# A change to a kernel

A Trainium2 kernel in raw Bass. Each change is traced through the code before it is run; then its result is given, and at the end why.

## The inputs

From the reference program:

~~~python
kernel_name = 'mk_vit_tower_d2_tok_img768_r4_2e4bf3'
~~~

The reference program's inputs, by name, type and shape:

~~~text
x: float32 [16, 3, 96, 96]
L0_tok_ln1_g: float32 [768]
L0_tok_ln1_b: float32 [768]
L0_tok_W_lin: float32 [768, 192]
L0_tok_b_lin: float32 [192]
L0_tok_ln2_g: float32 [192]
L0_tok_ln2_b: float32 [192]
L0_tok_pos_embedding: float32 [1, 37, 192]
L0_tok_cls_token: float32 [1, 1, 192]
L0_attn_W_in: float32 [192, 768]
L0_attn_W_x: float32 [384, 128]
L0_attn_W_dt: float32 [384, 384]
L0_attn_b_dt: float32 [384]
L0_attn_A_log: float32 [64]
L0_attn_D: float32 [384]
L0_attn_W_out: float32 [384, 192]
L0_ffn_gate_weight: float32 [8, 192]
L0_ffn_w1: float32 [8, 192, 768]
L0_ffn_b1: float32 [8, 768]
L0_ffn_w2: float32 [8, 768, 192]
L0_ffn_b2: float32 [8, 192]
L1_attn_w_qkv: float32 [192, 576]
L1_attn_w_out: float32 [192, 192]
L1_attn_b_out: float32 [192]
L1_attn_ln_g: float32 [192]
L1_attn_ln_b: float32 [192]
L1_ffn_Wg: float32 [192, 8]
L1_ffn_W1: float32 [8, 192, 384]
L1_ffn_b1: float32 [8, 384]
L1_ffn_W2: float32 [8, 384, 192]
L1_ffn_b2: float32 [8, 192]
~~~

## The kernel

This version passes the check below. Parts that the changes do not touch are left out, as marked.

~~~python
from contextlib import ExitStack
import concourse.bass as bass
from concourse import mybir
ALU = mybir.AluOpType
ACT = mybir.ActivationFunctionType
F32 = mybir.dt.float32
FR = mybir.dt.float32r
BF16 = mybir.dt.bfloat16
I32 = mybir.dt.int32
AX_X = mybir.AxisListType.X
B, CH, IMG, PATCH = 16, 3, 96, 16
G = IMG // PATCH
N = G * G
T = N + 1
TOK = B * T
D = 192
P = 96
K = D // P
PD = CH * PATCH * PATCH
DI = 2 * D
KI = DI // P
NS = 64
E = 8
NH, HD = 12, 16
HG = 4
NG = NH // HG
EPS = 1e-5
BANK = 512
TT5 = 5
TPAD = TT5 * 128
HALVES = ((0, TOK // 2), (TOK // 2, TOK))
def halves(x):
    return x.rearrange("p (i f) -> p i f", i=2)
ROW_BLIN, ROW_LN2G, ROW_LN2B, ROW_BDT, ROW_D = 0, 2, 4, 6, 10
ROW_BOUT, ROW_LNG, ROW_LNB, ROW_GW, ROW_CLS, ROW_POS = 14, 16, 18, 20, 36, 38
NROWS = ROW_POS + 2 * T
# ... lines 37 to 42 left out
def layer_norm_pe(pe, s, x, sq, over, mean_ps, var_ps, pieces):
    for p, (a, b) in enumerate(pieces):
        for k in range(K):
            mm = pe.matmul(mean_ps[p][0:P, 0:b - a], over, x[:, k, a:b], start=(k == 0), stop=(k == K - 1))
        mm.then_inc(s["mean"], 1)
    for p, (a, b) in enumerate(pieces):
        pe.wait_ge(s["squared"], s["base"] + p + 1)
        for k in range(K):
            mm = pe.matmul(var_ps[p][0:P, 0:b - a], over, sq[:, k, a:b], start=(k == 0), stop=(k == K - 1))
        mm.then_inc(s["var"], 1)
def layer_norm_act(act, s, xc, sq, std, eps, var_ps, pieces):
    act.activation(s["first"][:, :], eps[:, :], ACT.Sqrt)
    for p, (a, b) in enumerate(pieces):
        act.wait_ge(s["centred"], s["base"] + p + 1)
        act.activation(sq[:, :, a:b], xc[:, :, a:b], ACT.Square).then_inc(s["squared"], 1)
    for p, (a, b) in enumerate(pieces):
        act.wait_ge(s["var"], s["base"] + p + 1)
        act.activation(std[:, a:b], var_ps[p][0:P, 0:b - a], ACT.Sqrt, bias=eps).then_inc(s["std"], 1)
def layer_norm_dve(dve, s, x, xc, std, out, mean_ps, pieces):
    for p, (a, b) in enumerate(pieces):
        dve.wait_ge(s["mean"], s["base"] + p + 1)
        dve.tensor_tensor(xc[:, :, a:b], x[:, :, a:b],
                          mean_ps[p][0:P, 0:b - a].unsqueeze(1).to_broadcast([P, K, b - a]),
                          ALU.subtract).then_inc(s["centred"], 1)
    for p, (a, b) in enumerate(pieces):
        dve.wait_ge(s["std"], s["base"] + p + 1)
        dve.reciprocal(std[:, a:b], std[:, a:b]).then_inc(s["rstd"], 1)
        dve.wait_ge(s["rstd"], s["base"] + p + 1)
        dve.tensor_tensor(out[:, :, a:b], xc[:, :, a:b],
                          std[:, a:b].unsqueeze(1).to_broadcast([P, K, b - a]),
                          ALU.mult).then_inc(s["out"], 1)
def build_tower(nc, A, out):
    with ExitStack() as whole:
        def sem(name):
            return whole.enter_context(nc.semaphore(name))
        def sb_in(ctx, tag=""):
            return lambda name, shape, dt=F32: ctx.enter_context(nc.sbuf_tensor(tag + name, shape, dt))
        sb = sb_in(whole)
        PS = whole.enter_context(nc.psum_tensor("PS", [128, 8 * BANK], F32))
        def bank(i, n=1):
            return PS[:, i * BANK:(i + n) * BANK]
        def pair(i):
            return halves(bank(i, 2))[:, :, 0:TOK // 2]
        h = sb("h", [P, K, TOK])
        ident = sb("ident", [128, 128])
        over = sb("over", [P, P])
        ones = sb("ones", [128, 128])
        eps = sb("eps", [128, 1])
        V = sb("V", [P, NROWS])
        VB = sb("VB", [128, NROWS_B])
        xn = sb("xn", [P, K, TPAD])
        xc = sb("xc", [P, K, TOK])
        sq = sb("sq", [P, K, TOK])
        std = sb("std", [P, TOK])
        norm = dict(layer_norm_sems(sem), first=sb("first_sqrt", [P, 1]))
        build_tokens(nc, A, sem, sb_in, bank, locals())
        build_scan_block(nc, A, sem, sb_in, bank, locals())
        build_moe(nc, A, sem, sb_in, bank, locals(), layer=0)
        build_attention(nc, A, sem, sb_in, bank, locals())
        build_moe(nc, A, sem, sb_in, bank, locals(), layer=1, out=out)
def build_tokens(nc, A, sem, sb_in, bank, g):
    h, ident, over, ones, eps, V, VB = (g[n] for n in ("h", "ident", "over", "ones", "eps", "V", "VB"))
    xc, sq, std = (g[n] for n in ("xc", "sq", "std"))
    NP = B * N
    pieces = ((0, NP // 2), (NP // 2, NP))
    with ExitStack() as ctx:
        sb = sb_in(ctx)
# ... lines 110 to 115 left out
        wl = sb("wl", [128, CH, 2, D])
# ... lines 117 to 143 left out
        x_v = A["x"].rearrange("b c (g p) w -> b g c (p w)", g=G)
        with nc.Block() as block:
            @block.sync
            def _(sp):
                for c in range(CH):
                    sp.dma_start(img[:, c, :, :, :].rearrange("q p n w -> q (p n w)"), x_v[:, :, c, :]).then_inc(s_img[c], 16)
            @block.gpsimd
            def _(pool):
                pool.memset(ident[:, :], 0.0).then_inc(s_const, 1)
                pool.memset(ones[:, :], 1.0).then_inc(s_const, 1)
                pool.memset(over[:, :], 1.0 / D).then_inc(s_const, 1)
                pool.memset(eps[:, :], EPS).then_inc(s_const, 1)
                pool.wait_ge(s_const, 4)
                pool.affine_select(out=ident[:, :], in_=ident[:, :], compare_op=ALU.not_equal, fill=1.0,
                                   base=0, pattern=[[-1, 128]], channel_multiplier=1).then_inc(s_ident, 1)
            @block.scalar
            def _(act):
                for name, row, n in (("L0_tok_b_lin", ROW_BLIN, 2), ("L0_tok_ln2_g", ROW_LN2G, 2),
# ... lines 162 to 164 left out
                    act.dma_start(rows[row:row + n, :], A[name].rearrange("(r p) -> r p", p=P)).then_inc(s_rows, 16)
                act.dma_start(rows[ROW_GW:ROW_GW + 2 * E, :],
                              A["L0_ffn_gate_weight"].rearrange("e (r p) -> (e r) p", p=P)).then_inc(s_rows, 16)
                act.dma_start(rows[ROW_CLS:ROW_CLS + 2, :],
                              A["L0_tok_cls_token"].rearrange("a b (r p) -> (a b r) p", p=P)).then_inc(s_rows, 16)
                act.dma_start(rows[ROW_POS:NROWS, :],
                              A["L0_tok_pos_embedding"].rearrange("a t (r p) -> (a t r) p", p=P)).then_inc(s_rows, 16)
                act.dma_start(rows_b[ROW_B0:ROW_B1, :],
                              A["L0_ffn_b1"].rearrange("e (r p) -> (e r) p", p=128)).then_inc(s_rows, 16)
                act.dma_start(rows_b[ROW_B1:NROWS_B, :],
                              A["L1_ffn_b1"].rearrange("e (r p) -> (e r) p", p=128)).then_inc(s_rows, 16)
                act.dma_start(rows_1[0:2, :], A["L0_tok_ln1_g"].rearrange("(r p) -> r p", r=2)).then_inc(s_rows1, 16)
                act.dma_start(rows_1[2:4, :], A["L0_tok_ln1_b"].rearrange("(r p) -> r p", r=2)).then_inc(s_rows1, 16)
# ... lines 178 to 204 left out
            def _(pe):
# ... lines 206 to 227 left out
                for m in range(K):
                    for p, (a, b) in enumerate(pieces):
                        for j in range(2 * CH):
                            mm = pe.matmul(bank(4 + 2 * m + p)[0:P, 0:b - a], wl[:, j // 2, j % 2, m * P:(m + 1) * P],
                                           xT[:, j, a:b], start=(j == 0), stop=(j == 2 * CH - 1))
                        mm.then_inc(s_lin, 1)
# ... lines 234 to 236 left out
            def _(dve):
# ... lines 238 to 248 left out
                for n in range(G):
                    dve.tensor_scalar(normed[:, n, :, :], flat[:, :, n, :], mv[:, n, 0:1], rstd1[:, n:n + 1],
                                      ALU.subtract, ALU.mult).then_inc(s_norm, 1)
# ... lines 252 to 266 left out
def build_scan_block(nc, A, sem, sb_in, bank, g):
    h, ident, over, ones, eps, V = (g[n] for n in ("h", "ident", "over", "ones", "eps", "V"))
    pair = g["pair"]
    xn, xc, sq, std = (g[n] for n in ("xn", "xc", "sq", "std"))
    GRP = P // 4
    COLS = GRP * T
    STEPS = DI // 2 // GRP
    ROWS = 2 * 3 * KI
    bc_d = nc.dram_tensor("bc_rows", [B, ROWS, P, T], BF16).ap()
    with ExitStack() as ctx:
        sb = sb_in(ctx)
# ... lines 278 to 287 left out
        with ExitStack() as ctx2:
# ... lines 289 to 323 left out
            with nc.Block() as block:
                @block.sync
                def _(sp):
                    sp.dma_start(w_in[:, :, :], A["L0_attn_W_in"].rearrange("(k p) d -> p k d", p=P)).then_inc(s_w, 16)
                    sp.dma_start(w_dt[:, :, :], A["L0_attn_W_dt"].rearrange("(k p) d -> p k d", p=P)).then_inc(s_w, 16)
                    wx = A["L0_attn_W_x"].rearrange("(k p) d -> p k d", p=P)
                    for u in range(2):
                        sp.dma_start(w_b[:, :, u, :], wx[:, :, 0:NS]).then_inc(s_w, 16)
                        sp.dma_start(w_c[:, :, u, :], wx[:, :, NS:2 * NS]).then_inc(s_w, 16)
                        sp.dma_start(a_neg[u * NS:(u + 1) * NS, :],
                                     A["L0_attn_A_log"].rearrange("(n a) -> n a", a=1)).then_inc(s_al, 16)
                    sp.dma_start(w_out[:, :, :], A["L0_attn_W_out"].rearrange("(k p) d -> p k d", p=P)).then_inc(s_wout, 16)
                @block.gpsimd
                def _(pool):
                    pool.memset(c_diag[:, :, :], 0.0).then_inc(s_cz, 1)
                    pool.memset(sel[:, :, :, :], 0.0).then_inc(s_selz, 1)
                    pool.wait_ge(s_selz, 1)
                    n = 0
                    for part in range(3):
                        for half in range(2):
                            sv = sel[:, :, :, half * NS:(half + 1) * NS]
                            pool.affine_select(out=sv, in_=sv, compare_op=ALU.not_equal, fill=1.0,
                                               base=-(part * KI + 2 * half), pattern=[[-3 * KI, 2], [-1, 2], [0, NS]],
                                               channel_multiplier=1).then_inc(s_sel, 1)
                            n += 1
                            pool.wait_ge(s_sel, n)
                    for m in range(KI):
                        pool.wait_ge(s_lo, m + 1)
                        pool.tensor_tensor(dt[:, m, :], e[:, m, :], dt[:, m, :], ALU.subtract).then_inc(s_cor, 1)
                    for m in range(KI):
                        for w in range(2):
                            pool.wait_ge(s_hi, 2 * m + w + 1)
                            pool.tensor_tensor(res[w][:, m, :], (dt, dtx)[w][:, m, :], parts[:, w, 0, m, :],
                                               ALU.subtract).then_inc(s_r1, 1)
                @block.tensor
                def _(pe):
                    layer_norm_pe(pe, L, h, sq, over[:, :], [bank(0), bank(1)], [bank(2), bank(3)], HALVES)
                    pe.wait_ge(s_w, 6 * 16)
                    def project(grp, lhs, rhs, kk, width):
                        if grp >= 4:
                            if grp - 4 <= 8:
                                pe.wait_ge(s_evd, grp - 3)
                            else:
                                pe.wait_ge(s_eva, grp - 12)
                        for p, (a, b) in enumerate(HALVES):
                            for k in range(kk):
                                mm = pe.matmul(bank(2 * (grp % 4) + p)[0:width, 0:b - a], lhs[:, k, :], rhs[:, k, a:b], start=(k == 0), stop=(k == kk - 1))
                        mm.then_inc(s_pj, 1)
                    pe.wait_ge(L["std"], L["base"] + 2)
                    for p, (a, b) in enumerate(HALVES):
                        pe.wait_ge(L["out"], L["base"] + p + 1)
                        for m in range(KI):
                            for k in range(K):
                                mm = pe.matmul(bank(2 * m + p)[0:P, 0:b - a], w_in[:, k, m * P:(m + 1) * P], xn[:, k, a:b],
                                               start=(k == 0), stop=(k == K - 1))
                            if p:
                                mm.then_inc(s_pj, 1)
                    pe.wait_ge(s_evd, KI)
                    for m in range(KI):
                        project(KI + m, w_dt[:, :, m * P:(m + 1) * P], xp, KI, P)
                    project(8, w_b[:, :, :, :].rearrange("p k u n -> p k (u n)"), xp, KI, 128)
                    project(9, w_c[:, :, :, :].rearrange("p k u n -> p k (u n)"), xp, KI, 128)
                    for m in range(KI):
                        project(10 + m, w_in[:, :, DI + m * P:DI + (m + 1) * P], xn, K, P)
                @block.scalar
                def _(act):
# ... lines 390 to 420 left out
                def _(dve):
# ... lines 422 to 500 left out
        with nc.Block() as block:
            @block.sync
            def _(sp):
                def store(b, slot):
                    sp.dma_start(bc_d[bass.ds(b, 1)].rearrange("a r p t -> p (a r) t"),
                                 parts[:, :, :, :, bass.ds(b * T, T)].rearrange("p w i k t -> p (w i k) t")
                                 ).then_inc(s_wr[slot], 16)
                def load(b, slot):
                    sp.dma_start(rows[:, slot, :], bc_d[bass.ds(b, 1)].rearrange("a r p t -> (a r) (p t)")
                                 ).then_inc(s_rd[slot], 16)
                store(0, 0)
                store(1, 1)
                for b in range(2):
                    sp.wait_ge(s_wr[b], 16)
                    load(b, b)
                    store(b + 2, b)
                with sp.Fori(1, B // 2 - 1) as i:
                    for slot in range(2):
                        sp.wait_ge(s_pdt, STEPS * (2 * i + slot - 1))
                        sp.wait_ge(s_wr[slot], 16 * (i + 1))
                        load(2 * i + slot, slot)
                        store(2 * i + slot + 2, slot)
                for b in range(B - 2, B):
                    sp.wait_ge(s_wr[b % 2], 16 * (b // 2 + 1))
                    sp.wait_ge(s_pdt, STEPS * (b - 1))
                    load(b, b % 2)
            @block.tensor
            def _(pe):
                def spread(out, w, c, slot, done):
                    at = (c % (STEPS // 2)) * COLS
                    for x0, x1 in ((0, BANK), (BANK, COLS)):
                        mm = pe.matmul(out[:, x0:x1], sel[:, w, c // (STEPS // 2), :],
# ... lines 533 to 541 left out
                def sums(slot, first, last):
                    for t in range(first, last):
                        mm = pe.matmul(bank(6 + slot)[0:2 * T, 0:DI // 2],
# ... lines 545 to 548 left out
                def turn_y(b, slot):
                    pe.wait_ge(s_yc, b + 1)
                    for c in range(2):
                        mm = pe.transpose(bank(6 + slot)[0:P, 256 + c * 2 * T:256 + (c + 1) * 2 * T],
                                          y_tok[:, slot, c * P:(c + 1) * P], ident[0:2 * T, 0:2 * T])
                    mm.then_inc(s_yt, 1)
                def project_out(p, images_done):
                    pe.wait_ge(s_gy, images_done)
                    a, b = HALVES[p]
                    for m in range(K):
                        for k in range(KI):
                            mm = pe.matmul(bank(2 * m + p)[0:P, 0:b - a], w_out[:, k, m * P:(m + 1) * P], yT[:, k, a:b],
# ... lines 561 to 593 left out
            def _(act):
# ... lines 595 to 637 left out
            def _(pool):
                def image(b, turn, slot, last=False):
                    pool.wait_ge(s_bb, b + 1)
                    for c in range(PST):
                        pool.wait_ge(s_xs, PST * b + c + 1)
                        wait_count(pool, s_sc, STEPS * b + c - 3)
                        pool.tensor_tensor(u_[:, c % 4, :].rearrange("p (f t) -> p f t", t=T),
                                           xs[:, c % 4, :].rearrange("p (f t) -> p f t", t=T),
                                           bb[:, slot, :].unsqueeze(1).to_broadcast([128, GRP, T]),
                                           ALU.mult).then_inc(s_u, 1)
                images(pool, image)
            @block.vector
            def _(dve):
# ... lines 651 to 689 left out
def build_attention(nc, A, sem, sb_in, bank, g):
    h, ident, over, ones, eps, V = (g[n] for n in ("h", "ident", "over", "ones", "eps", "V"))
    pair = g["pair"]
    xn, xc, sq, std = (g[n] for n in ("xn", "xc", "sq", "std"))
    STEPS = B // 2
    TQ = 64
    with ExitStack() as ctx:
        sb = sb_in(ctx)
# ... lines 698 to 736 left out
        with nc.Block() as block:
            @block.sync
            def _(sp):
                sp.wait_ge(s_z, 2)
                wqkv = A["L1_attn_w_qkv"].rearrange("(k p) (w h d) -> p w k h d", p=P, w=3, h=NH)
                for w in range(2):
                    for k in range(K):
                        sp.dma_start(wq[:, w, k, :, 0:HD], wqkv[:, w, k, :, :]).then_inc(s_w, 16)
                sp.dma_start(wv[:, :, :], A["L1_attn_w_qkv"].rearrange("(k p) d -> p k d", p=P)[:, :, 2 * D:3 * D]).then_inc(s_w, 16)
                wo_v = A["L1_attn_w_out"].rearrange("(g j i) d -> j i g d", g=NG, j=HG)
                for j in range(HG):
                    sp.dma_start(wo[32 * j:32 * j + HD, :, :], wo_v[j]).then_inc(s_w, 16)
            @block.gpsimd
            def _(pool):
                pool.memset(wq[:, :, :, :, :], 0.0).then_inc(s_z, 1)
                pool.memset(wo[:, :, :], 0.0).then_inc(s_z, 1)
                pool.memset(keys[:, :, :, :, :], 0.0).then_inc(s_z, 1)
                pool.memset(q[:, :, :, T:TQ], 0.0).then_inc(s_z, 1)
                pool.memset(v[:, :, :, HD:32], 0.0).then_inc(s_z, 1)
            @block.tensor
            def _(pe):
                def scores(r):
                    if r >= 1:
                        pe.wait_ge(s_sub, 2 * r)
                    for c in range(NG):
                        mm = pe.matmul(bank(c)[:, 0:HG * 2 * T],
                                       q[:, c, 2 * r:2 * r + 2, :].rearrange("p b t -> p (b t)"),
                                       keys[:, c, r, :, :].rearrange("p j t -> p (j t)"), start=True, stop=True)
                    mm.then_inc(s_s, 1)
# ... lines 766 to 769 left out
                for w in range(2):
                    for c in range(NG):
# ... lines 772 to 776 left out
                        for p, (a, b) in enumerate(HALVES):
                            for k in range(K):
                                mm = pe.matmul(bank(2 * (n % 4) + p)[:, 0:b - a],
                                               wq[:, w, k, HG * c:HG * c + HG, :].rearrange("p h d -> p (h d)"),
                                               xn[:, k, a:b], start=(k == 0), stop=(k == K - 1))
                        mm.then_inc(s_qk, 1)
# ... lines 783 to 785 left out
                for b in range(B):
                    if b >= 4:
                        pe.wait_ge(s_ve, b - 3)
                    for k in range(K):
                        mm = pe.matmul(bank(4 + b % 4)[0:T, 0:D], xn[:, k, b * T:(b + 1) * T], wv[:, k, :],
                                       start=(k == 0), stop=(k == K - 1))
                    mm.then_inc(s_v, 1)
# ... lines 793 to 800 left out
                def values(r):
# ... lines 802 to 804 left out
                    for c in range(NG):
                        for j in range(HG):
                            for u in range(2):
                                mm = pe.matmul(bank(7)[32 * j:32 * j + 32, (2 * c + u) * T:(2 * c + u + 1) * T],
                                               v[:, 2 * r + u, HG * c + j, :],
                                               pT[:, r % 2, HG * c + j, 64 * u:64 * u + T], start=True, stop=True)
                    mm.then_inc(s_o, 1)
# ... lines 812 to 819 left out
                for m in range(K):
                    for p, (a, b) in enumerate(HALVES):
                        for c in range(NG):
                            mm = pe.matmul(bank(4 + 2 * m + p)[0:P, 0:b - a], wo[:, c, m * P:(m + 1) * P], oT[:, c, a:b],
                                           start=(c == 0), stop=(c == NG - 1))
                        mm.then_inc(s_y, 1)
# ... lines 826 to 828 left out
            def _(act):
# ... lines 830 to 844 left out
                def copy_probs(r):
# ... lines 846 to 848 left out
                    act.copy(pT[:, r % 2, :, :].rearrange("p n q -> p (n q)"), bank(4, 3)[0:T, :]).then_inc(s_pe, 1)
# ... lines 850 to 872 left out
            def _(dve):
                layer_norm_dve(dve, L, h, xc, std, xn, [bank(0), bank(1)], HALVES)
                def shift(r):
                    for u in range(2):
                        at = slice(TQ * u, TQ * (u + 1))
                        sv = bank(0, NG)[at].rearrange("p (c f) -> p c f", c=NG)[:, :, 0:HG * 2 * T] \
                            .rearrange("p c (j w t) -> p c j w t", j=HG, w=2)[:, :, :, u, :]
                        pv = pr[at, r % 2, :].rearrange("p (c j t) -> p c j t", j=HG, c=NG)
                        mv = mx[at, r % 2, :].rearrange("p (c j) -> p c j", j=HG)
# ... lines 882 to 886 left out
                        dve.tensor_tensor(pv, sv, mv.unsqueeze(3).to_broadcast([TQ, NG, HG, T]), ALU.subtract).then_inc(s_sub, 1)
                def normalise(r):
# ... lines 889 to 895 left out
                    dve.tensor_tensor(pn, pn, sm[:, s, :].unsqueeze(2).to_broadcast([128, NH, T]), ALU.mult).then_inc(s_pr, 1)
# ... lines 897 to 902 left out
                for b in range(B):
                    dve.wait_ge(s_v, b + 1)
                    dve.tensor_copy(v[:, b, :, 0:HD], bank(4 + b % 4)[0:T, 0:D].rearrange("p (h d) -> p h d", d=HD)).then_inc(s_ve, 1)
# ... lines 906 to 916 left out
def build_moe(nc, A, sem, sb_in, bank, g, layer, out=None):
    h, ident, over, ones, eps, V, VB = (g[n] for n in ("h", "ident", "over", "ones", "eps", "V", "VB"))
    pair = g["pair"]
    xn, xc, sq, std = (g[n] for n in ("xn", "xc", "sq", "std"))
    tag = f"moe{layer}"
    H = (H0, H1)[layer]
    MC = H // 128
    row_b1 = (ROW_B0, ROW_B1)[layer]
    gelu = (ACT.Gelu_apprx_tanh, ACT.Gelu)[layer]
    W1, W2, b2_d = ((A["L0_ffn_w1"], A["L0_ffn_w2"], A["L0_ffn_b2"]),
                    (A["L1_ffn_W1"], A["L1_ffn_W2"], A["L1_ffn_b2"]))[layer]
    CAP = 2 * TOK
    LAST = TOK - 4 * 128
# ... lines 930 to 941 stand in the diff
        b2 = sb("b2", [E, D])
        gate = sb("gate", [128, TT5, E])
        gT = sb("gT", [E, TPAD])
# ... lines 945 to 948 left out
        s_w1 = [sem(f"{tag}_w1_{s}") for s in range(2)]
        s_w2 = [sem(f"{tag}_w2_{s}") for s in range(2)]
        s_b2 = sem(f"{tag}_b2")
        s_pad = sem(f"{tag}_padded")
        s_m1 = sem(f"{tag}_first_product")
        s_hid = sem(f"{tag}_hidden")
        s_hhi = sem(f"{tag}_hidden_hi")
# ... lines 956 to 961 stand in the diff
        s_xhi = sem(f"{tag}_stream_hi")
        s_xlo = sem(f"{tag}_stream_lo")
        s_m2 = sem(f"{tag}_second_product")
# ... lines 965 to 973 left out
        L = dict(g["norm"], base=(LN_MOE0, LN_MOE1)[layer])
        WAYS, ROUNDS = 8, 10
        if layer == 0:
# ... lines 977 to 984 left out
            eq = sb("eq", [E, TOK])
            pre = sb("pre", [E, TOK])
            ones_r = sb("ones_r", [E, TOK])
# ... lines 988 to 997 left out
        else:
# ... lines 999 to 1005 left out
            pr = [sb(f"pr_{n}", [128, TT5]) for n in range(2)]
            fin = sb("fin", [128, TT5, D])
        with nc.Block() as block:
# ... lines 1009 to 1015 stand in the diff
                    sp.dma_start(w_g[:, :, :], A["L1_ffn_Wg"].rearrange("(k p) e -> p k e", p=P)).then_inc(s_wg, 16)
                sp.dma_start(b2[:, :], b2_d).then_inc(s_b2, 16)
                for s in range(2):
                    load1(s, s)
                    load2(s, s)
                for s in range(2):
                    sp.wait_ge(s_sp1, s + 1)
                    load1(s + 2, s)
                with sp.Fori(1, E // 2 - 1) as i:
                    for s in range(2):
                        sp.wait_ge(s_sp2, 2 * i + s - 1)
                        load2(2 * i + s, s)
                        sp.wait_ge(s_sp1, 2 * i + s + 1)
                        load1(2 * i + s + 2, s)
                for e in range(E - 2, E):
                    sp.wait_ge(s_sp2, e - 1)
                    load2(e, e % 2)
                if layer == 1:
                    ov = out.rearrange("b t d -> (b t) d")
                    sp.wait_ge(s_fin, TT5 + TT5)
                    sp.dma_start(ov[0:512].rearrange("(i p) d -> p i d", p=128), fin[:, 0:4, :]).then_inc(s_o, 16)
                    sp.dma_start(ov[512:TOK], fin[0:LAST, 4, :]).then_inc(s_o, 16)
                    sp.wait_ge(s_o, 32)
            @block.gpsimd
            def _(pool):
                pool.memset(xn[:, :, TOK:TPAD], 0.0).then_inc(s_pad, 1)
# ... lines 1042 to 1048 left out
                if layer == 0:
# ... lines 1050 to 1054 left out
                    pool.memset(cnt[:, :], 0.0).then_inc(s_pad, 1)
                    pool.memset(gT[:, :], 0.0).then_inc(s_pad, 1)
                    pool.affine_select(out=tri[:, :], in_=ones[0:E, 0:E], compare_op=ALU.is_ge, fill=0.0,
                                       base=-1, pattern=[[1, E]], channel_multiplier=-1).then_inc(s_pad, 1)
# ... lines 1059 to 1070 stand in the diff
                            pool.wait_ge(s_m2, NB2 * (e - 1))
                        pool.wait_ge(s_hhi, MC * e + m + 1)
                        pool.tensor_tensor(hid_p[s][1][:, m, :], hid[(s * MC + m) % 2][:, :],
                                           hid_p[s][0][:, m, :].bitcast(F32), ALU.subtract).then_inc(s_hlo, 1)
# ... lines 1075 to 1079 left out
            n_pad = 12 + WAYS if layer == 0 else 6 + E
            @block.tensor
            def _(pe):
# ... lines 1083 to 1085 left out
                wg = w_g if layer == 1 else V[:, ROW_GW:ROW_GW + K * E].rearrange("p (e k) -> p k e", k=K)
                def logits():
                    if layer == 1:
                        pe.wait_ge(s_wg, 16)
                    for i in range(TT5):
                        for k in range(K):
                            mm = pe.matmul(bank(7)[:, i * E:(i + 1) * E], xn[:, k, i * 128:(i + 1) * 128], wg[:, k, :],
                                           start=(k == 0), stop=(k == K - 1))
                    mm.then_inc(s_lg, 1)
# ... lines 1095 to 1098 left out
                def product1(e, s, turn, opening=False, between=None):
                    pe.wait_ge(s_sp1, e + 1)
                    for m in range(MC):
# ... lines 1102 to 1114 stand in the diff
                def product2(e, s, turn, opening=False, between=None):
                    pe.wait_ge(s_sp2, e + 1)
                    pe.wait_ge(s_hlo, MC * (e + 1))
                    for j in range(NB2):
                        if not opening:
                            pe.wait_ge(s_acc, NB2 * e - NB2 + j + 1)
                        for i in range(2 * j, min(2 * j + 2, TT5)):
                            c = min(128, TOK - i * 128)
                            n = 0
                            for m in range(MC):
                                for hi, wi in PASSES:
                                    mm = pe.matmul(bank(4 + j)[0:c, (i % 2) * D:(i % 2 + 1) * D],
                                                   hid_p[s][hi][:, m, i * 128:i * 128 + c], w2_p[s][wi][:, m, :],
                                                   start=(n == 0), stop=(n == 3 * MC - 1))
                                    n += 1
                            if i == min(2 * j + 1, TT5 - 1):
                                mm.then_inc(s_m2, 1)
# ... lines 1132 to 1138 left out
                def offset():
                    pe.wait_ge(s_oi, 1)
                    pe.matmul(bank(7)[0:E, 80:81], tri[:, :], pre[:, TOK - 1:TOK], start=True, stop=True).then_inc(s_of, 1)
                def turn_gates():
                    pe.wait_ge(s_g, 1)
# ... lines 1144 to 1150 stand in the diff
                        step = steps.pop(0) if steps else None
                        if step:
                            step()
# ... lines 1154 to 1177 left out
                if layer == 0:
                    for m in range(K):
                        for i in range(TT5):
# ... lines 1181 to 1183 left out
                            mm = pe.matmul(o, acc[:, i, m * P:(m + 1) * P], ident[:, 0:n], start=False, stop=True)
                        mm.then_inc(s_fin, 1)
                else:
                    for i in range(TT5):
                        n = 128 if i < TT5 - 1 else LAST
                        pe.matmul(bank(i)[0:n, 0:D], gT[:, i * 128:i * 128 + n], b2[:, :], start=True, stop=False,
                                  skip_group_check=True)
                        for k in range(K):
                            mm = pe.matmul(bank(i)[0:n, k * P:(k + 1) * P], h[:, k, i * 128:i * 128 + n],
                                           ident[0:P, 0:P], start=False, stop=(k == K - 1), skip_group_check=True)
                        mm.then_inc(s_fin, 1)
# ... lines 1195 to 1207 stand in the diff
                else:
                    act.activation(pr[1][:, :], m1[:, :], ACT.Exp).then_inc(s_ex, 1)
                act.wait_ge(s_pad, n_pad)
                def expert(e, s, opening=False):
                    for m in range(MC):
                        q = (s * MC + m) % 2
                        act.wait_ge(s_m1, MC * e + m + 1)
                        if not (opening and e == 0 and m < 2):
                            act.wait_ge(s_hlo, MC * e + m - 1)
                        act.activation(hid[q][:, :].rearrange("p (i f) -> p i f", i=2),
                                       bank(2 * q, 2).rearrange("p (i f) -> p i f", i=2)[:, :, 0:TOK // 2], gelu,
                                       bias=VB[:, bass.ds(row_b1 + MC * e + m, 1)]).then_inc(s_hid, 1)
                        if m == 0 and not opening:
                            act.wait_ge(s_m2, NB2 * (e - 1))
                        act.wait_ge(s_hid, MC * e + m + 1)
                        act.copy(hid_p[s][0][:, m, :], hid[q][:, :]).then_inc(s_hhi, 1)
                expert(0, 0, opening=True)
                expert(1, 1, opening=True)
                with act.Fori(1, E // 2) as i:
                    for s in range(2):
                        expert(2 * i + s, s)
            @block.vector
            def _(dve):
                layer_norm_dve(dve, L, h, xc, std, xn, [bank(0), bank(1)], HALVES)
                chain = [0]
                def link(ins):
                    chain[0] += 1
                    ins.then_inc(s_ch, 1)
# ... lines 1236 to 1245 stand in the diff
                        link(dve.tensor_scalar(digits[:, n, :], digit[:, :], float(1 << 3 * (ROUNDS - 1 - n)), None, ALU.mult))
                dve.wait_ge(s_lg, 1)
                lg = bank(7)[:, 0:TT5 * E].rearrange("p (i e) -> p i e", e=E)
                if layer == 0:
                    link(dve.tensor_reduce(m1[:, :], lg, AX_X, ALU.max))
                    dve.tensor_tensor(sc[:, :, :], lg, over_e(m1[:, :]), ALU.subtract).then_inc(s_ei, 1)
# ... lines 1252 to 1259 left out
                    for n in range(ROUNDS):
                        c_f = cand[:, :].bitcast(F32)
                        link(dve.tensor_tensor(above[:, :, :],
                                               sc[:, :, :].rearrange("p i e -> p (i e)").unsqueeze(1).to_broadcast([128, WAYS, TT5 * E]),
                                               c_f.unsqueeze(2).to_broadcast([128, WAYS, TT5 * E]), ALU.is_ge))
                        with nc.allow_low_precision(reason="counts up to 40, summed in float32 and exact in bfloat16"):
                            dve.tensor_reduce(cnt[:, :], above[:, :, :], AX_X, ALU.add).then_inc(s_ct, 1)
                        if n == 0:
                            dve.wait_ge(s_sTp, 1)
                            link(dve.tensor_copy(scT[:, 0:TOK], bank(5, 2)[0:E, 0:TOK]))
# ... lines 1270 to 1276 left out
                    with nc.allow_low_precision(reason="counts up to 40, summed in float32 and exact in bfloat16"):
# ... lines 1278 to 1280 left out
                    link(dve.tensor_scalar(eq[:, :], scT[:, 0:TOK], thr[0:E, :], None, ALU.is_equal))
                    dve.tensor_tensor_scan(pre[:, :], ones_r[:, :], eq[:, :], 0.0, ALU.mult, ALU.add).then_inc(s_oi, 1)
                    dve.wait_ge(s_of, 1)
                    link(dve.tensor_tensor(lim[:, :], need[0:E, :], bank(7)[0:E, 80:81], ALU.subtract))
                    link(dve.scalar_tensor_tensor(eq[:, :], pre[:, :], lim[:, 0:1], eq[:, :], ALU.is_le, ALU.mult))
                    link(dve.scalar_tensor_tensor(pre[:, :], scT[:, 0:TOK], thr[0:E, :], eq[:, :], ALU.is_gt, ALU.add))
                    dve.tensor_tensor(gT[:, 0:TOK], pre[:, :], scT[:, 0:TOK], ALU.mult).then_inc(s_g, 1)
                    dve.wait_ge(s_gp, 1)
                    link(dve.tensor_copy(gate[:, :, :].rearrange("p i e -> p (i e)"), bank(7)[:, 128:128 + TT5 * E]))
                else:
# ... lines 1291 to 1299 left out
                    dve.tensor_tensor(m1[:, :], top[1][:, :], top[0][:, :], ALU.subtract).then_inc(s_ei, 1)
# ... lines 1301 to 1309 left out
                def accumulate(e, opening=False):
                    for j in range(NB2):
# ... lines 1312 to 1314 left out
                        for i in range(2 * j, min(2 * j + 2, TT5)):
                            c = min(128, TOK - i * 128)
                            o = bank(4 + j)[0:c, (i % 2) * D:(i % 2 + 1) * D]
                            gs = gate[0:c, i, bass.ds(e, 1)]
                            if opening:
                                a = dve.tensor_scalar(acc[0:c, i, :], o, gs, None, ALU.mult)
                            else:
# ... lines 1322 to 1333 stand in the diff
                    dve.tensor_copy(w2_p[s][0][:, :, :], w2[s][:, :, :]).then_inc(s_v2, 1)
                    dve.wait_ge(s_v2, e - 1)
                    dve.tensor_tensor(w2_p[s][1][:, :, :], w2[s][:, :, :], w2_p[s][0][:, :, :].bitcast(F32),
                                      ALU.subtract).then_inc(s_sp2, 1)
# ... lines 1338 to 1348 left out
                if layer == 0:
                    for m in range(K):
                        dve.wait_ge(s_fin, m + 1)
                        dve.tensor_tensor(h[:, m, :], h[:, m, :], bank(2 * m, 2)[0:P, 0:TOK], ALU.add)
                else:
                    for i in range(TT5):
                        n = 128 if i < TT5 - 1 else LAST
                        dve.wait_ge(s_fin, TT5)
                        dve.tensor_tensor(fin[0:n, i, :], acc[0:n, i, :], bank(i)[0:n, 0:D], ALU.add).then_inc(s_fin, 1)
# ... lines 1358 to 1363 left out
def kernel(**inputs):
# ... lines 1365 to 1368 left out
    arrays, aps = {}, {}
    for name in _INS:
        a = _np.ascontiguousarray(inputs[name])
        arrays[f"in_{name}"] = a
        aps[name] = nc.dram_tensor(f"in_{name}", a.shape, mybir.dt.from_np(a.dtype), kind="ExternalInput").ap()
    shape = (B, T, D)
    out = nc.dram_tensor("out_tokens", shape, F32, kind="ExternalOutput").ap()
    build_tower(nc, aps, out)
    r = _run(nc, [arrays], core_ids=[0])
    return r.results[0]["out_tokens"]
~~~

## The check

Each version is built for the chip and then run in the instruction-level simulator with its race detector on. The run must end, and the outputs must be finite and agree with the reference within bounds. A version can fail by a data race, a semaphore race, a deadlock, NaN or inf, wrong values, a read of memory that it has not written, or a refusal by the build. The simulator fills memory that was never written with NaN and refuses most reads of bytes that still belong to an earlier tile.

## Change 1, to the kernel above

~~~diff
--- before.py
+++ after.py
@@ -930,12 +930,17 @@
     NB2 = 3
     with ExitStack() as ctx:
         sb = sb_in(ctx, f"{tag}_")
-        w1 = [sb(f"w1_{s}", [P, K, H]) for s in range(2)]
+        w1 = [sb(f"w1_{s}", [128, 2, H]) for s in range(2)]
         w2 = [sb(f"w2_{s}", [128, MC, D]) for s in range(2)]
-        w1_p = [[sb(f"w1_{x}_{s}", [P, K, H], FR) for x in ("hi", "lo")] for s in range(2)]
+        w1_p = [[sb(f"w1_hi_{s}", [128, 2, H], FR),
+                 sb(f"w1_lo_{s}", [128, H], FR)] for s in range(2)]
         w2_p = [[sb(f"w2_{x}_{s}", [128, MC, D], FR) for x in ("hi", "lo")] for s in range(2)]
         hid_p = [[sb(f"hid_{x}_{s}", [128, MC, TOK], FR) for x in ("hi", "lo")] for s in range(2)]
-        xn_p = [sb(f"xn_{x}", [P, K, TOK], FR) for x in ("hi", "lo")]
+        x_hi = sb("x_hi", [128, 2, TOK], FR)
+        x_lo = sb("x_lo", [128, 2, TOK], FR)
+        x_k1 = [sb(f"x_k1_{x}", [P, TOK], FR) for x in ("hi", "lo")]
+        SHIFTS = ((0, 96, 0), (32, 0, 1), (64, 32, 1))
+        TWICE = ((32, 64, 1), (64, 96, 1))
         hid = [sb(f"hid_{s}", [128, TOK]) for s in range(2)]
         PASSES = ((0, 0), (0, 1), (1, 0))
         acc = sb("acc", [128, TT5, D])
@@ -956,6 +961,7 @@
         s_hlo = sem(f"{tag}_hidden_lo")
         s_sp1 = sem(f"{tag}_w1_split")
         s_sp2 = sem(f"{tag}_w2_split")
+        s_spa = sem(f"{tag}_w1_part_split")
         s_whi = sem(f"{tag}_weights_hi")
         s_v1 = sem(f"{tag}_w1_hi")
         s_v2 = sem(f"{tag}_w2_hi")
@@ -1009,7 +1015,10 @@
             @block.sync
             def _(sp):
                 def load1(e, s):
-                    sp.dma_start(w1[s][:, :, :], W1[bass.ds(e, 1)].rearrange("a (k p) d -> p (a k) d", p=P)).then_inc(s_w1[s], 16)
+                    sp.dma_start(w1[s][:, 0, :], W1[bass.ds(e, 1), 0:128, :].rearrange("a p d -> p (a d)")).then_inc(s_w1[s], 16)
+                    for at in (0, 64):
+                        sp.dma_start(w1[s][at:at + 64, 1, :],
+                                     W1[bass.ds(e, 1), 128:D, :].rearrange("a p d -> p (a d)")).then_inc(s_w1[s], 16)
                 def load2(e, s):
                     sp.dma_start(w2[s][:, :, :], W2[bass.ds(e, 1)].rearrange("a (m p) d -> p (a m) d", p=128)).then_inc(s_w2[s], 16)
                 if layer == 1:
@@ -1059,12 +1068,20 @@
                 else:
                     for e in range(E):
                         pool.memset(em[:, :, e:e + 1], float(e - E)).then_inc(s_pad, 1)
-                for n, (w, wp, s_l, s_done) in enumerate(((w1, w1_p, s_w1, s_sp1), (w2, w2_p, s_w2, s_sp2))):
-                    for s in range(2):
-                        pool.wait_ge(s_l[s], 16)
-                        pool.wait_ge(s_whi, 2 * n + s + 1)
-                        pool.tensor_tensor(wp[s][1][:, :, :], w[s][:, :, :], wp[s][0][:, :, :].bitcast(F32),
-                                           ALU.subtract).then_inc(s_done, 1)
+                for s in range(2):
+                    pool.wait_ge(s_w1[s], 48)
+                    pool.wait_ge(s_whi, s + 1)
+                    pool.tensor_tensor(w1_p[s][1][:, :], w1[s][:, 0, :], w1_p[s][0][:, 0, :].bitcast(F32),
+                                       ALU.subtract).then_inc(s_spa, 1)
+                    pool.wait_ge(s_spa, s + 1)
+                    up = w1_p[s][0][64:128, 1, :]
+                    pool.tensor_tensor(up, w1[s][64:128, 1, :], up.bitcast(F32), ALU.subtract).then_inc(s_sp1, 1)
+                    pool.wait_ge(s_sp1, s + 1)
+                for s in range(2):
+                    pool.wait_ge(s_w2[s], 16)
+                    pool.wait_ge(s_whi, 2 + s + 1)
+                    pool.tensor_tensor(w2_p[s][1][:, :, :], w2[s][:, :, :], w2_p[s][0][:, :, :].bitcast(F32),
+                                       ALU.subtract).then_inc(s_sp2, 1)
                 def expert(e, s, opening=False):
                     for m in range(MC):
                         if m == 0 and not opening:
@@ -1102,13 +1119,13 @@
                         if not (opening and e == 0 and m < 2):
                             pe.wait_ge(s_hid, MC * e + m - 1)
                         for p, (a, b) in enumerate(HALVES):
-                            n = 0
-                            for k in range(K):
-                                for wi, xi in PASSES:
-                                    mm = pe.matmul(bank(2 * ((s * MC + m) % 2) + p)[:, 0:b - a],
-                                                   w1_p[s][wi][:, k, m * 128:(m + 1) * 128], xn_p[xi][:, k, a:b],
-                                                   start=(n == 0), stop=(n == 3 * K - 1))
-                                    n += 1
+                            c = slice(m * 128, (m + 1) * 128)
+                            w_hi, w_lo = w1_p[s]
+                            for n, (w, x) in enumerate(((w_hi[:, 0, c], x_hi[:, 0, a:b]), (w_lo[:, c], x_hi[:, 0, a:b]),
+                                                        (w_hi[:, 0, c], x_lo[:, 0, a:b]), (w_hi[:, 1, c], x_hi[:, 1, a:b]),
+                                                        (w_hi[0:64, 1, c], x_lo[0:64, 1, a:b]))):
+                                mm = pe.matmul(bank(2 * ((s * MC + m) % 2) + p)[:, 0:b - a], w, x,
+                                               start=(n == 0), stop=(n == 4))
                         mm.then_inc(s_m1, 1)
                         if between:
                             between()
@@ -1144,7 +1161,8 @@
                     for i in range(TT5):
                         t = pe.transpose(bank(7)[:, 128 + i * E:128 + (i + 1) * E], gT[:, i * 128:(i + 1) * 128], ident[0:E, 0:E])
                     t.then_inc(s_gp, 1)
-                pe.wait_ge(s_xlo, K)
+                pe.wait_ge(s_xhi, 2 + len(SHIFTS))
+                pe.wait_ge(s_xlo, 2 + len(SHIFTS) + len(TWICE))
                 if layer == 0:
                     steps = [None, None, turn_scores] + [lambda n=n: total(n) for n in range(ROUNDS + 1)] + [offset, turn_gates]
                     def one_step():
@@ -1195,13 +1213,16 @@
             @block.scalar
             def _(act):
                 layer_norm_act(act, L, xc, sq, std, eps[0:P, :], [bank(2), bank(3)], HALVES)
-                for w, wp, s_l in ((w1, w1_p, s_w1), (w2, w2_p, s_w2)):
+                for w, wp, s_l, loads in ((w1, w1_p, s_w1, 3), (w2, w2_p, s_w2, 1)):
                     for s in range(2):
-                        act.wait_ge(s_l[s], 16)
+                        act.wait_ge(s_l[s], 16 * loads)
                         act.copy(wp[s][0][:, :, :], w[s][:, :, :]).then_inc(s_whi, 1)
                 act.wait_ge(L["out"], L["base"] + 2)
-                for k in range(K):
-                    act.copy(xn_p[0][:, k, :], xn[:, k, 0:TOK]).then_inc(s_xhi, 1)
+                act.copy(x_k1[0][:, :], xn[:, 1, 0:TOK]).then_inc(s_xhi, 1)
+                act.copy(x_hi[0:P, 0, :], xn[:, 0, 0:TOK]).then_inc(s_xhi, 1)
+                act.wait_ge(s_xhi, 1)
+                for row, at, blk in SHIFTS:
+                    act.copy(x_hi[at:at + 32, blk, :], x_k1[0][row:row + 32, :]).then_inc(s_xhi, 1)
                 act.wait_ge(s_ei, 1)
                 if layer == 0:
                     act.activation(ex[:, :, :], sc[:, :, :], ACT.Exp).then_inc(s_ex, 1)
@@ -1236,10 +1257,15 @@
                     dve.wait_ge(s_ch, chain[0])
                 def over_e(x):
                     return x.unsqueeze(2).to_broadcast([128, TT5, E])
-                for k in range(K):
-                    dve.wait_ge(s_xhi, k + 1)
-                    dve.tensor_tensor(xn_p[1][:, k, :], xn[:, k, 0:TOK], xn_p[0][:, k, :].bitcast(F32),
-                                      ALU.subtract).then_inc(s_xlo, 1)
+                dve.wait_ge(s_xhi, 1)
+                dve.tensor_tensor(x_k1[1][:, :], xn[:, 1, 0:TOK], x_k1[0][:, :].bitcast(F32), ALU.subtract).then_inc(s_xlo, 1)
+                for row, at, blk in TWICE:
+                    dve.tensor_copy(x_hi[at:at + 32, blk, :], x_k1[0][row:row + 32, :]).then_inc(s_xlo, 1)
+                dve.wait_ge(s_xhi, 2)
+                dve.tensor_tensor(x_lo[0:P, 0, :], xn[:, 0, 0:TOK], x_hi[0:P, 0, :].bitcast(F32), ALU.subtract).then_inc(s_xlo, 1)
+                dve.wait_ge(s_xlo, 1)
+                for row, at, blk in SHIFTS:
+                    dve.tensor_copy(x_lo[at:at + 32, blk, :], x_k1[1][row:row + 32, :]).then_inc(s_xlo, 1)
                 dve.wait_ge(s_pad, n_pad)
                 if layer == 0:
                     for n in range(ROUNDS):
@@ -1322,12 +1348,13 @@
                                 a = dve.scalar_tensor_tensor(acc[0:c, i, :], o, gs, acc[0:c, i, :], ALU.mult, ALU.add)
                         a.then_inc(s_acc, 1)
                 def split1(e, s, turn):
-                    dve.wait_ge(s_w1[s], 16 * (turn + 1))
+                    dve.wait_ge(s_w1[s], 48 * (turn + 1))
                     dve.wait_ge(s_m1, MC * (e - 1))
                     dve.tensor_copy(w1_p[s][0][:, :, :], w1[s][:, :, :]).then_inc(s_v1, 1)
                     dve.wait_ge(s_v1, e - 1)
-                    dve.tensor_tensor(w1_p[s][1][:, :, :], w1[s][:, :, :], w1_p[s][0][:, :, :].bitcast(F32),
-                                      ALU.subtract).then_inc(s_sp1, 1)
+                    dve.tensor_tensor(w1_p[s][1][:, :], w1[s][:, 0, :], w1_p[s][0][:, 0, :].bitcast(F32), ALU.subtract)
+                    up = w1_p[s][0][64:128, 1, :]
+                    dve.tensor_tensor(up, w1[s][64:128, 1, :], up.bitcast(F32), ALU.subtract).then_inc(s_sp1, 1)
                 def split2(e, s, turn):
                     dve.wait_ge(s_w2[s], 16 * (turn + 1))
                     dve.wait_ge(s_m2, NB2 * (e - 1))
~~~

### Trace

1. The hunks in order.
- Allocations: `w1[s]` goes from [96, 2, H] to [128, 2, H]. The hi part of `w1_p[s]` has the same new shape and the lo part becomes [128, H]. `xn_p` becomes `x_hi` and `x_lo` [128, 2, TOK] plus `x_k1` [96, TOK] twice. `SHIFTS` and `TWICE` are new.
- Semaphores: one new `s_spa` per layer.
- sync: `load1` is three DMAs, 48 on `s_w1[s]`.
- gpsimd: the opening w1 split is two subtractions with waits on `s_spa` and `s_sp1`; the w2 split is a loop of its own.
- tensor: `product1` has five matmuls per half, on banks 2q and 2q+1.
- tensor: waits of 5 on `s_xhi` and 7 on `s_xlo`.
- scalar: w1 wait of 48; the x copies with shifts.
- vector: the x_lo chain with copies.
- vector: `split1` waits for 48 times (turn + 1) and does three operations.

2. Space. Per partition, `w1` and w1 hi keep their bytes. The two lo tensors shrink by 4H each, 8H together. `x_hi` and `x_lo` replace `xn_p` byte for byte. `x_k1` adds 2 × 592 × 4 = 4736 bytes. The net is 4736 − 8H, at most 4.6 KiB more, and less for any real H. The lines that set H0 and H1 are left out; any growth is small.

3. Does `load1` fill all that is read? `w1[s][:, 0, :]` takes W1 rows 0 to 127. `for at in (0, 64)` writes rows 128 to 191 (64 rows) to partitions 0–63 and again to 64–127 of block 1. Scalar's `act.copy(wp[s][0][:, :, :], w[s][:, :, :])` reads 128 × 2 × H, all written. The view "a p d -> p (a d)" groups a size-1 axis whose step is 192·H with d. The old view grouped (a k), where the steps were contiguous; here only the size of 1 makes the grouping harmless. The view addresses the same elements; whether the builder accepts the grouping is not shown by the printed lines, and a small doubt stays.

4. Counts on `s_w1[s]`. The Trainium skill's DMA page warns that DMAs in flight on one semaphore make intermediate values meaningless. The waits are for 48, the full sum of the three. Can a later batch top up an earlier wait? `load1(2, 0)` comes after `sp.wait_ge(s_sp1, 1)`, which the pool raises only after `pool.wait_ge(s_w1[s], 48)`. In the loop at i = 1, s = 0, the wait is `s_sp1` ≥ 3, meaning expert 2 is split, and then expert 4 loads. At i = 2, s = 1 it is ≥ 6, then expert 7 loads. The largest count is 4 × 48 = 192. Batches never overlap.

5. Opening split on gpsimd. With s = 0: wait for 48, wait for `s_whi` 1, lo = w − hi over block 0, `s_spa` 1, wait, then `up` on partitions 64–127 of block 1, `s_sp1` 1. `up` reads the hi value that scalar wrote and overwrites it in place with the lo value. Input and output are the same addresses, and each core owns its partitions. PE waits on `s_sp1`, so both results have landed because of the `s_spa` wait. Scalar's read of `w1[s]` is ordered before the reload through `s_whi`. The waits for w2 are `s_whi` 3 and 4, as before.

6. Could `pool.wait_ge(s_sp1, 2)` be met by a DVE increment for expert 2? That needs DVE's `split1(2)` to run before the pool's second increment. `split1(2)` needs `s_m1` ≥ MC, from expert 0 alone. The order of `split1` among the DVE calls is in left-out lines. The old order of increments (two from the pool, then DVE) is the same now, and `sp.wait_ge(s_sp1, s + 1)` with s = 1 already depended on it. The pool still finishes both w1 slots before the first `s_sp2`, which `product2(0)` needs. Nothing printed makes the new wait ambiguous.

7. `split1` on DVE for e = 2: the wait on `s_m1` ≥ MC means `product1(0)` has completed, so slot 0 of `w1_p` is free. Copy, `s_v1` 1, wait for ≥ 1, then lo without an increment, then `up` with `s_sp1`. Is the lo write covered by the increment of `up`? The PSUM page of the Trainium skill gives VectorE as strict FIFO, and `up` follows lo on that queue. The two touch disjoint bytes, [128, H] lo against block 1 of hi. lo reads hi block 0 only; `up` writes block 1 only. `accumulate` has the same shape: two operations per j, one increment on the last. For e = 7 the waits are `s_m1` ≥ 6·MC and `s_v1` ≥ 6, the sixth DVE split. The order holds for the reload of `w1[s]` too.

8. x on scalar. `x_k1[0]` holds features 96–191 in rows 0–95 (`s_xhi` 1); `x_hi[0:96, 0]` holds features 0–95 (2); after the wait for 1, SHIFTS put rows 0–31 at partitions 96–127 of block 0 (features 96–127), rows 32–63 at 0–31 of block 1 (128–159), and rows 64–95 at 32–63 of block 1 (160–191). Total 5, matching `2 + len(SHIFTS)`. All starts are 0, 32, 64 or 96 with 32 partitions. Inputs are float32r read back as float32r; values already rounded do not change under another rounding.

9. x on DVE. After `s_xhi` 1, `x_k1[1]` (`s_xlo` 1); TWICE copies hi rows 32–63 to 64–95 and rows 64–95 to 96–127 of block 1 (3); after `s_xhi` 2, `x_lo[0:96, 0]` (4); after `s_xlo` 1, three shifts (7). PE waits for 7. Does DVE write what scalar writes at the same time? Scalar writes `x_hi[96:128, 0]` and `x_hi[0:64, 1]`, DVE writes `x_hi[64:128, 1]`; disjoint. The subtraction reads `x_hi[0:96, 0]` only. Both SBUF inputs of each two-input DVE operation start in one quadrant: 0 and 0, or 64 and 64 for `up`, so the hang rule for differing quadrants does not arise.

10. `product1` arithmetic. Block 0: hi·hi, lo·hi, hi·lo over 128 features. Block 1: `w_hi[:, 1, c]` is [hi; lo] for features 128–191 against `x_hi[:, 1]` = [hi; hi], giving hi·hi + lo·hi; then `w_hi[0:64, 1, c]` against `x_lo[0:64, 1]` gives hi·lo. All three passes over 192 features are present. `x_lo[64:128, 1]` is never written; the slice [0:64] keeps it unread. The five matmuls run n = 0 to 4, with start at 0 and stop at 4, into one bank each; operands start at partition 0 on both sides. The 64-row one shares row start 0 with the full ones, and the TensorE page has MATMULs completing in program order.

11. Deadlock. Scalar reaches the x copies after `L["out"]`, which DVE raises earlier; DVE then waits on scalar's first two copies, and scalar waits on nothing of DVE's until `s_ei`. `s_xlo` reaches 7 before DVE's `n_pad` wait. The pool's new waits are each on its own preceding instruction. No cycle.

12. Weighing. Layout, counts and orders close. The riskiest new access is PE's read of `w1_hi` partitions 64–127 of block 1, rewritten in place; `pe.wait_ge(s_sp1, e + 1)` closes it, since `s_sp1` is raised by the `up` subtraction itself. The remaining doubts are the builder's view of the size-1 grouping and the unseen place of `split1(2)`. The forecast is a pass.

Verdict before the run: it passes the check (chance of passing: 83 in 100).

### Result

The version passed the check.

## Why change 1 passed

A near version failed with a data race:

~~~text
RaceCondition: Serialization hazard (Pool instruction with Q7 core 4 reading SBUF partitions 64-79 then Pool instruction with Q7 core 0 reading SBUF partitions 64-79): the earlier instruction is Pool instruction #164 and engine Pool is only synchronized with Pool instructions through #147 when the current instruction issues; two Q7 cores both reading, or both writing, the same 16 SBUF partitions at the same time can corrupt data and hang the Pool engine (seen on trn2 hardware). Make the Pool engine wait for the earlier instruction's completion before it issues the current one.
Earlier instruction:
[cut]
~~~

From that version to this one (the hunks that bear on the fault; 4 others are left out):

~~~diff
--- before.py
+++ after.py
@@ -974,4 +962,5 @@
         s_sp1 = sem(f"{tag}_w1_split")
         s_sp2 = sem(f"{tag}_w2_split")
+        s_spa = sem(f"{tag}_w1_part_split")
         s_whi = sem(f"{tag}_weights_hi")
         s_v1 = sem(f"{tag}_w1_hi")
@@ -1083,7 +1072,10 @@
                     pool.wait_ge(s_w1[s], 48)
                     pool.wait_ge(s_whi, s + 1)
-                    pool.tensor_tensor(w1_p[s][1][:, :], w1[s][:, 0, :], w1_p[s][0][:, 0, :].bitcast(F32), ALU.subtract)
+                    pool.tensor_tensor(w1_p[s][1][:, :], w1[s][:, 0, :], w1_p[s][0][:, 0, :].bitcast(F32),
+                                       ALU.subtract).then_inc(s_spa, 1)
+                    pool.wait_ge(s_spa, s + 1)
                     up = w1_p[s][0][64:128, 1, :]
                     pool.tensor_tensor(up, w1[s][64:128, 1, :], up.bitcast(F32), ALU.subtract).then_inc(s_sp1, 1)
+                    pool.wait_ge(s_sp1, s + 1)
                 for s in range(2):
                     pool.wait_ge(s_w2[s], 16)
~~~

The place that could most easily break is gpsimd's opening w1 split, where an instruction starting at partition 64 follows one starting at partition 0. Pool cores are counted from the operand's start partition. In the lo subtraction over 128 partitions, core 4 works on partitions 64–79; in the next, whose operand is `w1_p[s][0][64:128, 1, :]`, core 0 works on 64–79. The message gives the rule: two Q7 cores must not both read, or both write, the same 16 partitions at once. The bytes need not overlap.

The near version had the lo subtraction without an increment and `up` right behind it. Its message names exactly core 4 then core 0 on partitions 64–79. The differing lines are `ALU.subtract).then_inc(s_spa, 1)` with `pool.wait_ge(s_spa, s + 1)`, which make the Pool engine wait before `up`, and `pool.wait_ge(s_sp1, s + 1)`, which covers the reverse step from `up` to the next full-width instruction. The message prints instruction ids without code lines, but its order, core 4 then core 0, is that of the lo subtraction followed by `up`; the reverse step would read core 0 then core 4. The second wait's own necessity is not run. The other new order on DVE, lo then `up`, has no Q7 cores, and the two touch disjoint bytes.

On a chip. No chip run of this version is shown, and a pass in the simulator leaves that open.

The trace in hindsight. The forecast was right. Step 5 decided the Pool split, but on too narrow a reason: "each core owns its partitions" holds inside `up` and is false across these two instructions, since core 4 reads 64–79 in the lo subtraction and core 0 reads them in `up`. The `s_spa` wait it quoted is what keeps them apart; it credited that wait only with landing the results. The pool's `s_sp1` wait, which step 6 weighed only for ambiguity, keeps `up` apart from the next full-width instruction. Step 12 therefore named as riskiest the PE read, closed by `s_sp1`, and missed the core overlap. Step 3's doubt about the size-1 grouping is settled: the build took it. Step 6 leaned on left-out lines for the place of `split1(2)`; the clean run settles that for this checker. The counts 48, 192, 5 and 7 recount correctly. Step 7's "two operations per j" for `accumulate` is wrong for the last j, which with `NB2 = 3` and `TT5 = 5` has one; the comparison holds for the first two.

To carry over. When consecutive Pool instructions have operands starting at different partitions, recount which Q7 core serves each 16 partitions from each start, and look for a completion wait between them even if their bytes are disjoint.
